# A change to a kernel

A Trainium2 kernel in raw Bass. Each change is traced through the code before it is run; then its result is given, and at the end why.

## The inputs

From the reference program:

~~~python
kernel_name = 'mk_hybrid_d2_jaxref_r8_ca6d5e'
~~~

The reference program's inputs, by name, type and shape:

~~~text
L0_attn_a_X: float32 [16, 256, 128]
L0_attn_a_W_q: float32 [128, 256]
L0_attn_a_W_k: float32 [128, 256]
L0_attn_a_W_v: float32 [128, 256]
L0_attn_a_W_o: float32 [256, 128]
L0_attn_a_lambda_q1: float32 [8, 16]
L0_attn_a_lambda_k1: float32 [8, 16]
L0_attn_a_lambda_q2: float32 [8, 16]
L0_attn_a_lambda_k2: float32 [8, 16]
L0_attn_a_rms_scale: float32 [32]
L0_attn_b_Wq: float32 [128, 128]
L0_attn_b_Wk: float32 [128, 128]
L0_attn_b_Wv: float32 [128, 128]
L0_attn_b_Wo: float32 [128, 128]
L0_ffn_gate_w: float32 [128, 8]
L0_ffn_gate_b: float32 [8]
L0_ffn_sh_w1: float32 [128, 512]
L0_ffn_sh_b1: float32 [512]
L0_ffn_sh_w2: float32 [512, 128]
L0_ffn_sh_b2: float32 [128]
L0_ffn_ew1: float32 [8, 128, 512]
L0_ffn_eb1: float32 [8, 512]
L0_ffn_ew2: float32 [8, 512, 128]
L0_ffn_eb2: float32 [8, 128]
L1_attn_a_Wq: float32 [128, 128]
L1_attn_a_bq: float32 [128]
L1_attn_a_Wk: float32 [128, 128]
L1_attn_a_bk: float32 [128]
L1_attn_a_Wv: float32 [128, 128]
L1_attn_a_bv: float32 [128]
L1_attn_b_gamma1: float32 [128]
L1_attn_b_W_in: float32 [384, 128]
L1_attn_b_conv_w: float32 [192, 1, 4]
L1_attn_b_conv_b: float32 [192]
L1_attn_b_W_gates: float32 [384, 192]
L1_attn_b_b_gates: float32 [384]
L1_attn_b_forget_base: float32 [192]
L1_attn_b_W_out: float32 [128, 192]
L1_attn_b_gamma2: float32 [128]
L1_attn_b_W_grow: float32 [512, 128]
L1_attn_b_W_shrink: float32 [128, 256]
L1_ffn_norm1_w: float32 [128]
L1_ffn_norm2_w: float32 [128]
L1_ffn_wq: float32 [128, 128]
L1_ffn_wk: float32 [128, 128]
L1_ffn_wv: float32 [128, 128]
L1_ffn_wo: float32 [128, 128]
L1_ffn_router_w: float32 [128, 8]
L1_ffn_sh_gate: float32 [128, 256]
L1_ffn_sh_up: float32 [128, 256]
L1_ffn_sh_down: float32 [256, 128]
L1_ffn_e_gate: float32 [8, 128, 256]
L1_ffn_e_up: float32 [8, 128, 256]
L1_ffn_e_down: float32 [8, 256, 128]
~~~

## The kernel

This version passes the check below. Parts that the changes do not touch are left out, as marked.

~~~python
from contextlib import ExitStack
import concourse.bass as bass
from concourse import mybir
F32 = mybir.dt.float32
F32R = mybir.dt.float32r
BF16 = mybir.dt.bfloat16
ALU = mybir.AluOpType
ACT = mybir.ActivationFunctionType
AX = mybir.AxisListType.X
P = 128
D = 128
SEQ = 256
NSEQ = 16
TPS = SEQ // P
BLK = 512
TPB = BLK // P
NBLK = NSEQ * SEQ // BLK
PAD = TPB
NT = NSEQ * TPS + 2 * PAD
E = 8
E_CONST = 2.718281828459045
BIG = 1e30
class Chain:
    def __init__(self, eng, sem, base):
        self.eng, self.sem, self.base, self.n = eng, sem, base, 0
    def __call__(self, ins):
        self.n += 1
        ins.then_inc(self.sem, 1)
        self.eng.wait_ge(self.sem, self.base + self.n)
# ... lines 30 to 32 left out
    def sb(self, name, shape, dt=F32):
        return self.ctx.enter_context(self.nc.sbuf_tensor(name, shape, dt))
    def bank(self, name, banks=1):
        return self.ctx.enter_context(self.nc.psum_tensor(name, [P, 512 * banks], F32))
    def sem(self, name):
        s = self.nc.alloc_semaphore(name)
        self.sems.append(s)
        return s
# ... lines 41 to 44 left out
def split_weights(nc, tag, parts, width):
# ... lines 46 to 51 left out
    with nc.Block() as block:
        @block.sync
        def _(sp):
            for n, (loads, _, _) in enumerate(parts):
# ... lines 56 to 62 left out
        def _(act):
            for n, (loads, high, _) in enumerate(parts):
# ... lines 65 to 67 left out
        def _(dve):
            for n, (loads, high, low) in enumerate(parts):
                dve.wait_ge(high_done, n + 1)
                dve.tensor_tensor(low, raw[:, n % RING, :], high.bitcast(F32), ALU.subtract).then_inc(low_done, 1)
    st.close()
def expert_stage(nc, tag, kind, G, w):
    X, ident, WH, WL = G["X"], G["ident"], G["WH"], G["WL"]
    gelu = kind == "gelu"
    SRC = X if gelu else G["Y"]
    EW = 1024 if gelu else 768
    CH = 4 if gelu else 2
    U = (E + 1) * CH
    R = 4 if gelu else 3
    HB = 4 if gelu else 2
# ... lines 82 to 85 left out
    sb, sem = (lambda n, s, d=F32: st.sb(f"{tag}_{n}", s, d)), (lambda n: st.sem(f"{tag}_{n}"))
# ... lines 87 to 93 left out
    xT = sb("xT", [P, BLK])
    xh = [sb(f"xh{k}", [P, BLK], F32R) for k in range(2)]
    xl = [sb(f"xl{k}", [P, BLK], F32R) for k in range(2)]
    lg, l2, o1, o2, cc, ex, sel, comb = [sb(n, [P, TPB, E]) for n in ("lg", "l2", "o1", "o2", "cc", "ex", "sel", "comb")]
    r1, r2, r3 = [sb(n, [P, TPB]) for n in ("r1", "r2", "r3")]
    rank = sb("rank", [P, TPB, E])
# ... lines 100 to 102 left out
    gwh = sb("gwh", [P, E], F32R)
    gwl = sb("gwl", [P, E], F32R)
    cTh = [sb(f"cTh{k}", [E, BLK], F32R) for k in range(2)]
    cTl = [sb(f"cTl{k}", [E, BLK], F32R) for k in range(2)]
    selr = sb("selr", [E, E, D])
# ... lines 108 to 114 stand in the diff
    gl = [sb(f"gl{k}", [P, BLK], F32R) for k in range(R)]
    if gelu:
        b1 = sb("b1", [P, (E + 1) * CH])
        b2 = sb("b2", [P, 1])
        gb = sb("gb", [P, E])
# ... lines 120 to 122 left out
    else:
        s32 = sb("s32", [P, 2, BLK])
        nw = sb("nw", [P, 1])
    hb = [st.bank(f"{tag}_hb{k}", 1 if gelu else 2) for k in range(HB)]
    outb = [st.bank(f"{tag}_out{k}") for k in range(2)]
    misc = st.bank(f"{tag}_misc")
    wbb = st.bank(f"{tag}_wbb")
    started = sem("started")
    consts_in, const_ready, split_ready = sem("consts_in"), sem("const_ready"), sem("split_ready")
    mv_ready, rstd_ready, xn_ready, xadd_done = sem("mv_ready"), sem("rstd_ready"), sem("xn_ready"), sem("xadd_done")
    xT_psum, xT32_ready, xhigh_ready, xT_ready = sem("xT_psum"), sem("xT32_ready"), sem("xhigh_ready"), sem("xT_ready")
    logits_psum, lx_ready, ex_ready, comb_ready = sem("logits_psum"), sem("lx_ready"), sem("ex_ready"), sem("comb_ready")
    combT_psum, chigh_ready, combT_ready = sem("combT_psum"), sem("chigh_ready"), sem("combT_ready")
# ... lines 136 to 141 stand in the diff
    NCONST = 4 if gelu else 2
    with nc.Block() as block:
        @block.sync
        def _(sp):
            sp.dma_start(gwr[:, :], w["gate_w"]).then_inc(consts_in, 16)
            if gelu:
# ... lines 148 to 150 left out
                sp.dma_start(gb[:, :], w["gate_b"].rearrange("(a e) -> a e", a=1).to_broadcast([P, E])).then_inc(consts_in, 16)
# ... lines 152 to 154 left out
        NCIN = 16 * (6 if gelu else 2)
        @block.gpsimd
        def _(pool):
            pool.memset(econst[:, :, :], E_CONST)
            pool.memset(epst[:, :], w["eps"])
            pool.memset(half[:, :], -0.5)
            for e in range(E):
                pool.memset(rank[:, :, e:e + 1], float(E - e))
            pool.memset(selr[:, :, :], 0.0).then_inc(const_ready, 1)
# ... lines 164 to 170 stand in the diff
                    ch(pool.tensor_tensor(rs2[:, :], mv[:, :, 1], epst[:, 0:mv.shape[1]], ALU.add))
                else:
                    ch(pool.tensor_tensor(rs[:, :], mv[:, :, 0], mv[:, :, 0], ALU.mult))
                    ch(pool.tensor_tensor(rs2[:, :], rs[:, :], mv[:, :, 1], ALU.add))
                    ch(pool.tensor_tensor(rs[:, :], rs2[:, :], epst[:, :], ALU.add))
                pool.tensor_tensor(rs[:, :], (rs2 if gelu else rs)[:, :], half[:, :], ALU.pow).then_inc(rstd_ready, 1)
                assert ch.n == NPOOL
# ... lines 178 to 191 stand in the diff
            act.wait_ge(started, 1)
            def turn(b):
                act.wait_ge(xT_psum, b + 1)
                if gelu:
                    act.activation(xT[:, :], misc[:, :], ACT.Identity).then_inc(xT32_ready, 1)
                else:
                    act.activation(xT[:, :], misc[:, :], ACT.Identity, scale=nw[:, :]).then_inc(xT32_ready, 1)
            def high(b, n):
                act.wait_ge(hid_done, b * U + n + 1 + HB)
                act.wait_ge(g_free, b * U + n + 1)
                act.activation(gh[n % R][:, :], g32[:, n % R, :], ACT.Identity).then_inc(hi_done, 1)
            def spread(b, e):
                act.wait_ge(wb_psum, b * E + e)
                act.wait_ge(out_free, b * (E + 1) + e - 1 + 2)
                act.activation(wbc[:, e % 2, :], wbb[:, :], ACT.Identity).then_inc(wb_copied, 1)
            turn(0)
            with act.Fori(0, NBLK // 2) as i:
                for p in range(2):
                    b = i * 2 + p
                    for n in range(U):
                        e, c = divmod(n, CH)
                        act.wait_ge(h_psum, b * U + n + 1)
                        if gelu:
                            act.wait_ge(g_free, b * U + n + 1)
                            act.activation(g32[:, n % R, :], hb[n % HB][:, :], ACT.Gelu_apprx_tanh, bias=b1[:, n:n + 1])
                            act.activation(gh[n % R][:, :], hb[n % HB][:, :], ACT.Gelu_apprx_tanh,
                                           bias=b1[:, n:n + 1]).then_inc(hid_done, 1)
                        else:
# ... lines 220 to 235 stand in the diff
            dve.tensor_copy(gwh[:, :], gwr[:, :])
            dve.tensor_copy(selE[:, :, :], selr[:, :, :]).then_inc(split_ready, 1)
            if gelu:
                dve.tensor_copy(eb2h[:, :], eb2r[:, :]).then_inc(split_ready, 1)
            dve.wait_ge(split_ready, 2 if gelu else 1)
            dve.tensor_tensor(gwl[:, :], gwr[:, :], gwh[:, :].bitcast(F32), ALU.subtract).then_inc(split_ready, 1)
            if gelu:
                dve.tensor_tensor(eb2l[:, :], eb2r[:, :], eb2h[:, :].bitcast(F32), ALU.subtract).then_inc(split_ready, 1)
            def stat(b):
                ch = Chain(dve, prep_chain, b * NPREP)
# ... lines 246 to 252 left out
            def norm(b):
                dve.wait_ge(rstd_ready, b + 1)
                for t in range(TPB):
                    if gelu:
                        last = dve.tensor_scalar(xn[:, t, :], SB_[:, b + 1, t, :], mv[:, t, 0:1], rs[:, t:t + 1], ALU.subtract, ALU.mult)
# ... lines 258 to 260 left out
            def split_x(b, q):
                dve.wait_ge(xT32_ready, b + 1)
                dve.tensor_copy(xh[q][:, :], xT[:, :]).then_inc(xhigh_ready, 1)
                dve.wait_ge(xhigh_ready, b + 1)
# ... lines 265 to 292 stand in the diff
                dve.wait_ge(ex_ready, b * k + 1)
                ch(dve.reduce_sum(r1[:, :], ex[:, :, :], AX))
                if gelu:
                    ch(dve.tensor_tensor(cc[:, :, :], ex[:, :, :], sel[:, :, :], ALU.mult))
                    ch(dve.reduce_sum(r2[:, :], cc[:, :, :], AX))
                    ch(dve.scalar_tensor_tensor(r3[:, :], r1[:, :], 1e-9, r2[:, :], ALU.mult, ALU.add))
                    ch(dve.reciprocal(r1[:, :], r3[:, :]))
                else:
# ... lines 301 to 312 stand in the diff
                dve.wait_ge(chigh_ready, b + 1)
                dve.tensor_tensor(cTl[q][:, :], misc[0:E, :], cTh[q][:, :].bitcast(F32), ALU.subtract).then_inc(combT_ready, 1)
            def spread(b, e):
                dve.wait_ge(wb_psum, b * E + e)
                dve.wait_ge(out_free, b * (E + 1) + e - 1 + 2)
                dve.tensor_copy(wbc[:, e % 2, :], wbb[:, :]).then_inc(wb_copied, 1)
            def combine(b, e, q):
                ob = b * (E + 1) + e
                dve.wait_ge(g_free, b * U + (e + 1) * CH + R)
                if e == 0:
                    if gelu:
                        ins = dve.tensor_scalar(acc[:, q, :], outb[(q + e) % 2][:, :], b2[:, :], None, ALU.add)
                    else:
# ... lines 326 to 336 stand in the diff
            def finish(k):
                dve.wait_ge(fin_psum, k + 1)
                if gelu:
                    dve.wait_ge(xadd_done, k + 1)
                dve.tensor_tensor(XB[:, k, :, :], XB[:, k, :, :], misc[:, :].rearrange("p (t d) -> p t d", d=D), ALU.add).then_inc(fin_done, 1)
            stat(0)
            norm(0)
# ... lines 344 to 349 stand in the diff
                    b = i * 2 + p
                    for n in range(U):
                        e, c = divmod(n, CH)
                        if gelu:
                            dve.wait_ge(hid_done, b * U + n + 1 + HB)
                            dve.tensor_tensor(gl[n % R][:, :], g32[:, n % R, :], gh[n % R][:, :].bitcast(F32), ALU.subtract).then_inc(lo_done, 1)
                            if c == 2 and e + 1 <= E:
                                spread(b, e + 1)
                            if c == 1 and e >= 1:
                                combine(b, e - 1, p)
                            at = {5: 0, 8: 1, 11: 2, 15: 3, 19: 4, 23: 5, 27: 6}.get(n)
                        else:
                            dve.wait_ge(silu_done, b * U + n + 1)
# ... lines 363 to 371 stand in the diff
                            stat(b + 1)
                        elif at == 2:
                            norm(b + 1)
                        elif at == 3:
                            split_x(b + 1, 1 - p)
                        elif at == 4:
                            route1(b + 1)
                        elif at == 5:
# ... lines 380 to 388 stand in the diff
            pe.wait_ge(split_ready, 4 if gelu else 2)
            pe.wait_ge(started, 1)
            def product(out, pairs, first=True, last=True):
                for k, (sh, sl, mh, ml) in enumerate(pairs):
                    pe.matmul(out, sh, mh, start=first and k == 0, stop=False)
# ... lines 394 to 396 left out
            def turn(b):
                pe.wait_ge(xn_ready, b + 1)
                for t in range(TPB):
                    last = pe.transpose(misc[:, t * P:(t + 1) * P], xn[:, t, :], ident[:, :])
                last.then_inc(xT_psum, 1)
            def route(b, q):
                pe.wait_ge(xT_ready, b + 1)
                for t in range(TPB):
                    c = slice(t * P, (t + 1) * P)
                    last = product(misc[:, t * E:(t + 1) * E], [(xh[q][:, c], xl[q][:, c], gwh[:, :], gwl[:, :])])
                last.then_inc(logits_psum, 1)
            def turn_comb(b):
                pe.wait_ge(comb_ready, b + 1)
                for t in range(TPB):
                    last = pe.transpose(misc[0:E, t * P:(t + 1) * P], comb[:, t, :], ident[:, :])
                last.then_inc(combT_psum, 1)
            def first(b, n, q):
                pe.wait_ge(hid_done, b * U + n + 1)
                e, c = divmod(n, CH)
                o = e * EW + c * P
                last = product(hb[n % HB][:, 0:512], [(WH[:, o:o + P], WL[:, o:o + P], xh[q][:, :], xl[q][:, :])])
                if not gelu:
                    o += CH * P
                    last = product(hb[n % HB][:, 512:1024], [(WH[:, o:o + P], WL[:, o:o + P], xh[q][:, :], xl[q][:, :])])
                last.then_inc(h_psum, 1)
            def second(b, n, q):
                e, c = divmod(n, CH)
                ob = b * (E + 1) + e
                o = outb[(q + e) % 2][:, :]
                if c == 0:
                    pe.wait_ge(out_free, ob + 1)
                pe.wait_ge(lo_done, b * U + n + 1)
                k = e * EW + (EW - CH * P) + c * P
                bias = gelu and e == 0 and c == 0
                if bias:
                    product(o, [(eb2h[:, :], eb2l[:, :], cTh[q][:, :], cTl[q][:, :])], True, False)
                last = product(o, [(WH[:, k:k + P], WL[:, k:k + P], gh[n % R][:, :], gl[n % R][:, :])],
                               c == 0 and not bias, c == CH - 1)
# ... lines 435 to 444 stand in the diff
            turn(0)
            route(0, 0)
            turn_comb(0)
            pe.wait_ge(combT_ready, 1)
            for n in range(LAG):
                first(0, n, 0)
            with pe.Fori(0, NBLK // 2) as i:
                for p in range(2):
                    b = i * 2 + p
                    for n in range(U):
                        e, c = divmod(n, CH)
                        if n + LAG < U:
                            first(b, n + LAG, p)
                        else:
                            first(b + 1, n + LAG - U, 1 - p)
# ... lines 460 to 466 stand in the diff
                            pe.wait_ge(fin_done, b + 1)
                            turn(b + 1)
                        elif at == 2:
# ... lines 470 to 476 stand in the diff
    G = {}
    G["X"] = ctx.enter_context(nc.sbuf_tensor("X", [P, NT, D], F32))
    G["Y"] = ctx.enter_context(nc.sbuf_tensor("Y", [P, NT, D], F32))
    G["ident"] = ctx.enter_context(nc.sbuf_tensor("ident", [P, P], F32))
# ... lines 481 to 537 left out
def attention_stage(nc, tag, kind, G, w):
# ... lines 539 to 557 left out
    sb, sem = (lambda n, s, d=F32: st.sb(f"{tag}_{n}", s, d)), (lambda n: st.sem(f"{tag}_{n}"))
# ... lines 559 to 571 left out
    V = [sb(f"V_{k}", [P, TPS, NV, OV]) for k in range(2)]
# ... lines 573 to 581 left out
    credit = sb("credit", [P, 16])
# ... lines 583 to 604 left out
    misc = st.bank(f"{tag}_misc")
# ... lines 606 to 615 left out
    QK = [f"QK{k}" for k in range(NTL)]
    free = [(1, 2), (1, 3)] + [(g, j) for g in (2, 3) for j in range(4)]
    at = {(0, 2): "ctxT", (0, 3): "y", (1, 0): "T"} | dict(zip(free, QK + ["V"]))
    before = ["T"] + QK + ["V", "mT"]
    order = []
    for g in range(NQ):
        order += [at[g, j] for j in range(QUAD) if (g, j) in at] + [f"mT{g}"]
    NM, N0 = len(order), len(before)
    lead = {n: k for k, n in enumerate(before)}
# ... lines 625 to 628 left out
    with nc.Block() as block:
        @block.sync
        def _(sp):
# ... lines 632 to 636 left out
            if diff:
                for k, name in enumerate(("lambda_q1", "lambda_q2", "lambda_k1", "lambda_k2")):
                    sp.dma_start(lamr[:, k, :], w[name].rearrange("h d -> (h d)").unsqueeze(0).to_broadcast([P, NV * DH])).then_inc(w_in, 16)
# ... lines 640 to 645 left out
        def _(pool):
# ... lines 647 to 658 left out
            pool.memset(credit[:, 15:16], 0.0).then_inc(c_pool, 1)
# ... lines 660 to 672 left out
            pool.memset(credit[:, 14:15], 0.0).then_inc(c_pool, 1)
# ... lines 674 to 677 left out
            def root(b):
                pool.wait_ge(mv_ready, b + 1)
                ch = Chain(pool, pool_chain, b * NROOT)
                ch(pool.tensor_tensor(rs2[:, :], mv[:, :, 1], epst[:, 0:mv.shape[1]], ALU.add))
                last = pool.tensor_tensor(rs[:, :], rs2[:, :], half[:, 0:TPS], ALU.pow)
                if full:
                    ch(last)
                    ch(pool.tensor_tensor(rs2[:, :], rs[:, :], rs[:, :], ALU.mult))
                    ch(pool.tensor_tensor(rs3[:, :], rs2[:, :], mv[:, :, 1], ALU.mult))
                    ch(pool.tensor_tensor(rs2[:, :], rs3[:, :], epsr[:, :], ALU.add))
                    last = pool.tensor_tensor(rs3[:, :], rs2[:, :], half[:, 0:TPS], ALU.pow)
                last.then_inc(rstd_ready, 1)
            def maxima(q):
                pool.wait_ge(s_free, 2 + (q + 1) * QUAD)
                pool.tensor_tensor(mh[:, :, :], mx[:, :, :], nil[:, :].rearrange("p (t j) -> p t j", t=TPS), ALU.add).then_inc(m_high, 1)
# ... lines 693 to 696 left out
                pool.tensor_tensor(padm[:, :, :, :, 3 * DH + 1], raw_m, src, ALU.subtract).then_inc(m_ready, 1)
            def head_root(k):
# ... lines 699 to 701 left out
                pool.tensor_tensor(sm2[:, :], sm[:, :], eps_dv[:, :], ALU.add).then_inc(ss_mean, 1)
# ... lines 703 to 722 left out
        def _(act):
            act.wait_ge(started, 1)
            def turned(m):
                act.wait_ge(misc_full, m + 1)
                act.activation(xT[:, :], misc[:, 0:SEQ], ACT.Identity, scale=insc[:, :] if full else 1.0).then_inc(misc_read, 1)
            def high(m, k, nqk):
                act.wait_ge(misc_full, m + 1)
                if k % 2:
                    act.activation(hi2[:, :], misc[:, :], ACT.Identity, bias=colc[:, 2:3]).then_inc(qk_high, 1)
                else:
                    act.activation(hi2[:, :], misc[:, :], ACT.Identity).then_inc(qk_high, 1)
# ... lines 734 to 748 left out
            def ctx_turned(m):
                act.wait_ge(misc_full, m + 1)
                act.activation(cT[:, :], misc[:, 0:NC * SEQ], ACT.Identity, scale=outsc[:, :] if diff else 1.0).then_inc(misc_read, 1)
# ... lines 752 to 774 left out
        def _(dve):
            for j, s in enumerate([s_free] * 2 + [t_free] * 4 + [p_free] * 4 + [o_free] * RO):
                dve.memset(credit[:, j:j + 1], 0.0).then_inc(s, 1)
# ... lines 778 to 793 left out
            dve.reduce_sum(rvec[:, :], rows[:, :, :], AX).then_inc(w_step, 1)
# ... lines 795 to 812 left out
            if diff:
                dve.tensor_tensor(lamp[:, :, :], lamr[:, 0:2, :], lamr[:, 2:4, :], ALU.mult).then_inc(w_step, 1)
                dve.wait_ge(w_step, 3)
                dve.reduce_sum(lams[:, :], lamp[:, :, :].rearrange("p a (h d) -> p (a h) d", d=DH), AX).then_inc(w_step, 1)
                dve.memset(wmap[:, :, 0:1], 1.0)
                dve.wait_ge(c_pool, 6)
                dve.tensor_tensor(lamp[:, 0, 0:NV], lame[:, NV:2 * NV], lame[:, 0:NV], ALU.subtract).then_inc(w_step, 1)
# ... lines 820 to 822 left out
            dve.memset(credit[:, 13:14], 0.0).then_inc(started, 1)
# ... lines 824 to 843 left out
            def split_x(b, m):
# ... lines 845 to 847 left out
                dve.tensor_tensor(xl[:, :], xT[:, :], xh[:, :].bitcast(F32), ALU.subtract).then_inc(xT_ready, 1)
            def stack(b, m, k, q):
                dve.wait_ge(qk_high, b * NTL + k + 1)
                n, c = k % 2, slice((k // 2) * 512, (k // 2 + 1) * 512)
                dve.scalar_tensor_tensor((KS if n else Q1)[q][:, c], hi2[:, :].bitcast(F32), colc[:, n:n + 1], misc[:, :], ALU.mult, ALU.add).then_inc(misc_read, 1)
            def top(hg, j):
                dve.wait_ge(s_psum, hg + 1)
                dve.reduce_max(mx[:, :, j], sbank[j % 2][:, :].rearrange("p (t k) -> p t k", t=TPS), AX).then_inc(s_free, 1)
            def with_max(m, g, q):
                dve.wait_ge(misc_full, m + 1)
                c = slice(g * QT * SEQ, (g + 1) * QT * SEQ)
                dve.tensor_tensor(Q2[g % 2][:, :], Q1[q][:, c].bitcast(F32), misc[:, 0:QT * SEQ], ALU.add).then_inc(misc_read, 1)
            def normalise(k):
# ... lines 861 to 863 left out
                if not diff:
                    dve.tensor_tensor(ctx[:, :, :].rearrange("p t (h d) -> p t h d", d=DV), O[:, :, :, 0:DV],
                                      rec[:, :, :].unsqueeze(3).to_broadcast([P, TPS, NMAP, DV]), ALU.mult).then_inc(ctx_ready, 1)
# ... lines 867 to 873 left out
                dve.reduce_sum(ss[:, :], T2[:, 0, :, :], AX).then_inc(ss_ready, 1)
            def normalise2(k):
                if diff:
                    dve.wait_ge(rr_ready, k + 1)
                    dve.tensor_tensor(ctx[:, :, :].rearrange("p t (h d) -> p (t h) d", d=DV), Dd[:, :, :, :].rearrange("p t h d -> p (t h) d"),
                                      rr[:, :].unsqueeze(2).to_broadcast([P, TPS * NV, DV]), ALU.mult).then_inc(ctx_ready, 1)
            def split_ctx(k, m):
# ... lines 881 to 883 left out
                dve.tensor_tensor(cTl[:, :], cT[:, :], cTh[:, :].bitcast(F32), ALU.subtract).then_inc(cT_ready, 1)
            def add_y(k, m, q):
                dve.wait_ge(misc_full, m + 1)
                y = misc[:, 0:SEQ].rearrange("p (t d) -> p t d", d=D)
                if full:
                    dve.tensor_tensor(YS[:, k + S0 - 1, :, :], y, xhat[:, q, :, :], ALU.add).then_inc(misc_read, 1)
                    dve.wait_ge(misc_read, m + 1)
                    dve.memset(credit[:, 12:13], 0.0).then_inc(y_done, 1)
                else:
                    dve.tensor_tensor(XS[:, k + S0 - 1, :, :], XS[:, k + S0 - 1, :, :], y, ALU.add).then_inc(misc_read, 1)
# ... lines 894 to 1062 left out
def single_head_stage(nc, tag, G, w):
# ... lines 1064 to 1068 left out
    sb, sem = (lambda n, s, d=F32: st.sb(f"{tag}_{n}", s, d)), (lambda n: st.sem(f"{tag}_{n}"))
# ... lines 1070 to 1076 left out
    QT, KT, V = [sb(f"QT{k}", [P, SEQ]) for k in range(2)], [sb(f"KT{k}", [P, SEQ]) for k in range(2)], [sb(f"V{k}", [P, TPS, D]) for k in range(2)]
    m, nm, rsum, rinv = sb("m", [P, TPS]), sb("nm", [P, TPS]), sb("rsum", [P, TPS]), sb("rinv", [P, TPS])
    Pm, PT = sb("Pm", [P, TPS, SEQ]), sb("PT", [P, TPS, SEQ])
    xb, qkb, vb, scb, ptb, ob = [st.bank(f"{tag}_{n}") for n in ("xb", "qkb", "vb", "scb", "ptb", "ob")]
# ... lines 1081 to 1083 left out
    with nc.Block() as block:
        @block.sync
        def _(sp):
# ... lines 1087 to 1090 left out
            sp.dma_start(bv[:, :], w["bv"].unsqueeze(0).to_broadcast([P, D])).then_inc(w_in, 16)
        @block.gpsimd
        def _(pool):
# ... lines 1094 to 1096 left out
            def root(b):
                pool.wait_ge(mv_ready, b + 1)
                pool.tensor_tensor(rs2[:, :], mv[:, :, 1], epst[:, 0:mv.shape[1]], ALU.add).then_inc(var_ready, 1)
                pool.wait_ge(var_ready, b + 1)
                pool.tensor_tensor(rs[:, :], rs2[:, :], half[:, :], ALU.pow).then_inc(rstd_ready, 1)
# ... lines 1102 to 1130 left out
        def _(dve):
# ... lines 1132 to 1147 left out
            def values(b, q):
                dve.wait_ge(v_psum, b + 1)
                dve.tensor_tensor(V[q][:, :, :], vb[:, 0:SEQ].rearrange("p (t d) -> p t d", d=D),
                                  bv[:, :].unsqueeze(1).to_broadcast([P, TPS, D]), ALU.add).then_inc(v_ready, 1)
# ... lines 1152 to 1156 left out
            with dve.Fori(0, NSEQ // 2) as i:
                for p in range(2):
                    b = i * 2 + p
                    dve.wait_ge(s_psum, b + 1)
                    dve.reduce_max(m[:, :], scb[:, :].rearrange("p (t k) -> p t k", t=TPS), AX).then_inc(m_ready, 1)
# ... lines 1162 to 1213 left out
HC = HID // 2
CONV = 4
def recurrence_in_stage(nc, tag, G, w):
# ... lines 1217 to 1222 left out
    sb, sem = (lambda n, s, d=F32: st.sb(f"{tag}_{n}", s, d)), (lambda n: st.sem(f"{tag}_{n}"))
    spare, credit = sb("spare", [P, 1]), sb("credit", [P, 2])
    epst = sb("epst", [P, 4])
    stats, mv, half = sb("stats", [P, TPB, 6]), sb("mv", [P, TPB, 2]), sb("half", [P, TPB])
    rs, r2, r3, rq = [sb(n, [P, TPB]) for n in ("rs", "r2", "r3", "rq")]
# ... lines 1228 to 1233 left out
    with nc.Block() as block:
# ... lines 1235 to 1239 left out
        def _(pool):
# ... lines 1241 to 1244 left out
            def root(b):
                pool.wait_ge(mv_ready, b + 1)
                ch = Chain(pool, pool_chain, b * 4)
                ch(pool.tensor_tensor(r2[:, :], mv[:, :, 1], epst[:, 0:mv.shape[1]], ALU.add))
                ch(pool.tensor_tensor(rs[:, :], r2[:, :], half[:, :], ALU.pow))
                ch(pool.tensor_tensor(r3[:, :], rs[:, :], rs[:, :], ALU.mult))
                ch(pool.tensor_tensor(r2[:, :], r3[:, :], mv[:, :, 1], ALU.mult))
                pool.tensor_tensor(rq[:, :], r2[:, :], half[:, :], ALU.pow).then_inc(rstd_ready, 1)
# ... lines 1253 to 1268 left out
        def _(dve):
# ... lines 1270 to 1292 left out
            for k, s in enumerate((gate_done, v_done)):
                dve.memset(credit[:, k:k + 1], 0.0).then_inc(s, 1)
# ... lines 1295 to 1318 left out
def recurrence_stage(nc, tag, G, w):
# ... lines 1320 to 1324 left out
    sb, sem = (lambda n, s, d=F32: st.sb(f"{tag}_{n}", s, d)), (lambda n: st.sem(f"{tag}_{n}"))
# ... lines 1326 to 1329 left out
    credit = sb("credit", [HC, 6])
    eps2 = sb("eps2", [HC, 1])
    ex, al, be, t1, xg, hh = [sb(n, [HC, 4 if n == "ex" else 2, BLK]) for n in ("ex", "al", "be", "t1", "xg", "hh")]
    gb = [st.bank(f"{tag}_g{k}") for k in range(4)]
    yb = st.bank(f"{tag}_y")
    w_in, prep, vc_step, vc_ready, g_psum, ex_ready, sg_step, sg_ready = [sem(n) for n in ("w_in", "prep", "vc_step", "vc_ready", "g_psum", "ex_ready", "sg_step", "sg_ready")]
    al_ready, one_ready, be_step, be_ready, xi_ready, xg_ready, h_ready, gh_ready, y_psum, y_done = [sem(n) for n in ("al_ready", "one_ready", "be_step", "be_ready", "xi_ready", "xg_ready", "h_ready", "gh_ready", "y_psum", "y_done")]
    with nc.Block() as block:
# ... lines 1338 to 1350 left out
        def _(act):
            act.wait_ge(prep, 1)
            act.activation(sp_[:, 0:2], fb[:, :], ACT.Abs).then_inc(prep, 1)
            act.wait_ge(prep, 2)
            act.activation(sp_[:, 2:4], sp_[:, 0:2], ACT.Exp, scale=-1.0).then_inc(prep, 1)
            act.wait_ge(prep, 3)
            act.activation(sp_[:, 0:2], sp_[:, 2:4], ACT.Ln, bias=eps[:, 1:2]).then_inc(prep, 1)
            with act.Fori(0, NBLK) as b:
# ... lines 1359 to 1363 left out
                last.then_inc(ex_ready, 1)
# ... lines 1365 to 1376 left out
        def _(dve):
            for k, s in enumerate((xi_ready, h_ready, ex_ready, y_psum, y_done, al_ready)):
                dve.memset(credit[:, k:k + 1], 0.0).then_inc(s, 1)
# ... lines 1380 to 1382 left out
            dve.tensor_scalar(nbg[:, :], bg[:, :], -1.0, None, ALU.mult).then_inc(prep, 1)
            dve.wait_ge(prep, 4)
            dve.tensor_scalar(ca[:, :], fb[:, :], 0.0, None, ALU.max).then_inc(vc_step, 1)
            dve.wait_ge(vc_step, 1)
            dve.tensor_tensor(ca[:, :], ca[:, :], sp_[:, 0:2], ALU.add).then_inc(vc_step, 1)
# ... lines 1388 to 1402 left out
            with dve.Fori(0, NBLK) as b:
                dve.wait_ge(xi_ready, b + 1)
                conv(b)
                dve.wait_ge(ex_ready, b + 2)
                dve.tensor_scalar(ex[:, :, :], ex[:, :, :], 1.0, None, ALU.add).then_inc(sg_step, 1)
# ... lines 1408 to 1410 left out
                dve.tensor_scalar(t1[:, :, :], t1[:, :, :], -1.0, 1.0, ALU.mult, ALU.add).then_inc(one_ready, 1)
# ... lines 1412 to 1424 left out
                dve.tensor_tensor(YB[:, b + 1, :, :], YB[:, b + 1, :, :], yb[:, :].rearrange("p (t d) -> p t d", d=D), ALU.add).then_inc(y_done, 1)
        @block.tensor
        def _(pe):
            pe.wait_ge(w_in, 96)
            with pe.Fori(0, NBLK) as b:
                pe.wait_ge(vc_ready, b + 1)
                pe.wait_ge(ex_ready, b + 1)
# ... lines 1432 to 1442 left out
def gated_mlp_stage(nc, tag, G, w):
# ... lines 1444 to 1447 left out
    sb, sem = (lambda n, s, d=F32: st.sb(f"{tag}_{n}", s, d)), (lambda n: st.sem(f"{tag}_{n}"))
    spare, credit = sb("spare", [P, 1]), sb("credit", [P, 2])
    stats, mv, half = sb("stats", [P, TPB, 6]), sb("mv", [P, TPB, 2]), sb("half", [P, TPB])
    rs, r2, r3 = [sb(n, [P, TPB]) for n in ("rs", "r2", "r3")]
# ... lines 1452 to 1454 left out
    xb, ob = st.bank(f"{tag}_xb"), st.bank(f"{tag}_ob")
# ... lines 1456 to 1458 left out
    with nc.Block() as block:
# ... lines 1460 to 1465 left out
        def _(pool):
            pool.memset(half[:, :], -0.5).then_inc(half_set, 1)
            pool.wait_ge(half_set, 1)
            def root(b):
                pool.wait_ge(mv_ready, b + 1)
                ch = Chain(pool, pool_chain, b * 2)
                ch(pool.tensor_tensor(r2[:, :], mv[:, :, 0], mv[:, :, 0], ALU.mult))
                ch(pool.tensor_tensor(r3[:, :], r2[:, :], mv[:, :, 1], ALU.add))
                pool.tensor_tensor(rs[:, :], r3[:, :], half[:, :], ALU.pow).then_inc(rstd_ready, 1)
                pool.tensor_tensor(XB[:, b + 1, :, :], XB[:, b + 1, :, :], YB[:, b + 1, :, :], ALU.add).then_inc(x_added, 1)
# ... lines 1476 to 1489 left out
        def _(dve):
# ... lines 1491 to 1509 left out
            def add(b):
                dve.wait_ge(o_psum, b + 1)
                dve.wait_ge(x_added, b + 1)
                dve.tensor_tensor(XB[:, b + 1, :, :], XB[:, b + 1, :, :], ob[:, :].rearrange("p (t d) -> p t d", d=D), ALU.add).then_inc(x_done, 1)
            for k, s in enumerate((m_ready, x_done)):
                dve.memset(credit[:, k:k + 1], 0.0).then_inc(s, 1)
# ... lines 1516 to 1590 left out
~~~

## The check

Each version is built for the chip and then run in the instruction-level simulator with its race detector on. The run must end, and the outputs must be finite and agree with the reference within bounds. A version can fail by a data race, a semaphore race, a deadlock, NaN or inf, wrong values, a read of memory that it has not written, or a refusal by the build. The simulator fills memory that was never written with NaN and refuses most reads of bytes that still belong to an earlier tile. The race detector takes semaphore waits and drains, with what follows from them, as order. Queue order serves between TensorE's matmuls and transposes, except in the row-tile case below; on another engine it does not order a compute instruction's write after an earlier compute instruction's read, whatever the distance. It also counts as data races, when nothing orders them, two engines on one PSUM bank and 32-partition quadrant, reads included; two matmuls from different row tiles of one tiling mode into one bank and quadrant; and two Pool instructions in which different Q7 cores both read or both write the same 16 partitions, the cores being counted from each operand's start partition. A wait on an engine's compute instruction covers its earlier compute instructions. Most reads of SBUF or PSUM bytes last written under another tensor's name are refused, padding included.

## Change 1, to the kernel above

~~~diff
--- before.py
+++ after.py
@@ -108,7 +108,7 @@
     selE = sb("selE", [E, E, D], F32R)
     wbc = sb("wbc", [P, 2, BLK])
     acc = sb("acc", [P, 2, BLK])
-    tmp = sb("tmp", [P, BLK])
+    tmp = sb("tmp", [P, 2, BLK])
     credit = sb("credit", [P, 16])
     g32 = sb("g32", [P, R, BLK])
     gh = [sb(f"gh{k}", [P, BLK], F32R) for k in range(R)]
@@ -136,6 +136,7 @@
     prep_chain, pool_chain = sem("prep_chain"), sem("pool_chain")
     h_psum, silu_done, hid_done, hi_done, lo_done, g_free = [sem(n) for n in ("h_psum", "silu_done", "hid_done", "hi_done", "lo_done", "g_free")]
     wb_psum, wb_copied, out_free, acc_step = [sem(n) for n in ("wb_psum", "wb_copied", "out_free", "acc_step")]
+    tmp_ready = sem("tmp_ready")
     fin_psum, fin_done = sem("fin_psum"), sem("fin_done")
     NPREP = 19 if gelu else 20
     NPOOL = 1 if gelu else 3
@@ -164,7 +165,7 @@
             pool.wait_ge(const_ready, 1)
             pool.affine_select(out=selr[:, :, :], in_=selr[:, :, :], compare_op=ALU.not_equal, fill=1.0, base=0,
                                pattern=[[-1, E], [0, D]], channel_multiplier=1).then_inc(const_ready, 1)
-            def prep(b):
+            def root(b):
                 pool.wait_ge(mv_ready, b + 1)
                 ch = Chain(pool, pool_chain, b * NPOOL)
                 if gelu:
@@ -178,14 +179,35 @@
                 if gelu:
                     pool.wait_ge(xn_ready, b + 1)
                     pool.tensor_tensor(XB[:, b + 1, :, :], XB[:, b + 1, :, :], xn[:, :, :], ALU.add).then_inc(xadd_done, 1)
+            def exponentials(b, steps):
                 k = 1 if gelu else 2
-                for j in range(k):
+                for j in steps:
                     pool.wait_ge(lx_ready, b * k + j + 1)
                     pool.tensor_tensor(ex[:, :, :], econst[:, :, :], l2[:, :, :], ALU.pow).then_inc(ex_ready, 1)
             pool.memset(spare2[:, :], 0.0).then_inc(xadd_done, 1)
-            prep(0)
-            with pool.Fori(0, NBLK) as b:
-                prep(b + 1)
+            root(0)
+            exponentials(0, range(1 if gelu else 2))
+            if gelu:
+                with pool.Fori(0, NBLK) as b:
+                    root(b + 1)
+                    exponentials(b + 1, range(1))
+                return
+            def accumulate(b, e, q):
+                pool.wait_ge(tmp_ready, b * E + e + 1)
+                pool.wait_ge(acc_step, b * E + e + 2)
+                pool.tensor_tensor(acc[:, q, :], acc[:, q, :], tmp[:, e % 2, :], ALU.add).then_inc(acc_step, 1)
+            with pool.Fori(0, NBLK // 2) as i:
+                for p in range(2):
+                    b = i * 2 + p
+                    accumulate(b - 1, E, 1 - p)
+                    root(b + 1)
+                    for e in range(1, E):
+                        accumulate(b, e, p)
+                        if e == 3:
+                            exponentials(b + 1, [0])
+                        elif e == 4:
+                            exponentials(b + 1, [1])
+            accumulate(NBLK - 1, E, 1)
         @block.scalar
         def _(act):
             act.wait_ge(consts_in, NCIN)
@@ -220,16 +242,19 @@
                             act.activation(s32[:, n % 2, :], hb[n % HB][:, 0:512], ACT.Silu).then_inc(silu_done, 1)
                             if n >= 1:
                                 high(b, n - 1)
-                            if c == 1 and e + 1 <= E:
-                                spread(b, e + 1)
-                        if n == (13 if gelu else 6):
+                            if c == 1 and e >= 1:
+                                spread(b, e)
+                        if n == (13 if gelu else 8):
                             turn(b + 1)
                     if not gelu:
                         high(b, U - 1)
         @block.vector
         def _(dve):
-            for j, s in enumerate([hid_done] * HB + [g_free] * R + [out_free] * 2 + [wb_copied, acc_step]):
+            for j, s in enumerate([hid_done] * HB + [g_free] * R + [out_free] * (2 if gelu else 1) + [wb_copied] + [acc_step] * (1 if gelu else 2)):
                 dve.memset(credit[:, j:j + 1], 0.0).then_inc(s, 1)
+            if not gelu:
+                dve.memset(outb[1][:, :], 0.0)
+                dve.memset(wbc[:, 0, :], 0.0)
             dve.memset(acc[:, :, :], 0.0).then_inc(started, 1)
             dve.wait_ge(consts_in, NCIN)
             dve.wait_ge(const_ready, 2)
@@ -265,28 +290,33 @@
                 dve.tensor_tensor(xl[q][:, :], xT[:, :], xh[q][:, :].bitcast(F32), ALU.subtract).then_inc(xT_ready, 1)
             def bc(a):
                 return a.unsqueeze(2).to_broadcast([P, TPB, E])
-            def route1(b):
-                ch = Chain(dve, prep_chain, b * NPREP + 1)
-                dve.wait_ge(logits_psum, b + 1)
-                lp = misc[:, 0:TPB * E].rearrange("p (t e) -> p t e", e=E)
-                if gelu:
-                    ch(dve.tensor_tensor(lg[:, :, :], lp, gb[:, :].unsqueeze(1).to_broadcast([P, TPB, E]), ALU.add))
-                else:
-                    ch(dve.tensor_copy(lg[:, :, :], lp))
-                ch(dve.reduce_max(r1[:, :], lg[:, :, :], AX))
-                dve.tensor_tensor(l2[:, :, :], lg[:, :, :], bc(r1[:, :]), ALU.subtract).then_inc(lx_ready, 1)
-                ch(dve.tensor_tensor(cc[:, :, :], lg[:, :, :], bc(r1[:, :]), ALU.is_equal))
-                ch(dve.tensor_tensor(o1[:, :, :], cc[:, :, :], rank[:, :, :], ALU.mult))
-                ch(dve.reduce_max(r2[:, :], o1[:, :, :], AX))
-                ch(dve.tensor_tensor(cc[:, :, :], o1[:, :, :], bc(r2[:, :]), ALU.is_equal))
-                ch(dve.scalar_tensor_tensor(o2[:, :, :], cc[:, :, :], -3e38, lg[:, :, :], ALU.mult, ALU.add))
-                ch(dve.reduce_max(r1[:, :], o2[:, :, :], AX))
-                ch(dve.tensor_tensor(o1[:, :, :], o2[:, :, :], bc(r1[:, :]), ALU.is_equal))
-                ch(dve.tensor_tensor(o2[:, :, :], o1[:, :, :], rank[:, :, :], ALU.mult))
-                ch(dve.reduce_max(r2[:, :], o2[:, :, :], AX))
-                ch(dve.tensor_tensor(o1[:, :, :], o2[:, :, :], bc(r2[:, :]), ALU.is_equal))
-                ch(dve.tensor_tensor(sel[:, :, :], o1[:, :, :], cc[:, :, :], ALU.add))
-                assert ch.n == 13
+            def route1(b, first=1, last=13):
+                if first == 1:
+                    ch = Chain(dve, prep_chain, b * NPREP + 1)
+                    dve.wait_ge(logits_psum, b + 1)
+                    lp = misc[:, 0:TPB * E].rearrange("p (t e) -> p t e", e=E)
+                    if gelu:
+                        ch(dve.tensor_tensor(lg[:, :, :], lp, gb[:, :].unsqueeze(1).to_broadcast([P, TPB, E]), ALU.add))
+                    else:
+                        ch(dve.tensor_copy(lg[:, :, :], lp))
+                    ch(dve.reduce_max(r1[:, :], lg[:, :, :], AX))
+                    dve.tensor_tensor(l2[:, :, :], lg[:, :, :], bc(r1[:, :]), ALU.subtract).then_inc(lx_ready, 1)
+                    ch(dve.tensor_tensor(cc[:, :, :], lg[:, :, :], bc(r1[:, :]), ALU.is_equal))
+                    ch(dve.tensor_tensor(o1[:, :, :], cc[:, :, :], rank[:, :, :], ALU.mult))
+                if first <= 5 and last >= 8:
+                    ch = Chain(dve, prep_chain, b * NPREP + 5)
+                    ch(dve.reduce_max(r2[:, :], o1[:, :, :], AX))
+                    ch(dve.tensor_tensor(cc[:, :, :], o1[:, :, :], bc(r2[:, :]), ALU.is_equal))
+                    ch(dve.scalar_tensor_tensor(o2[:, :, :], cc[:, :, :], -3e38, lg[:, :, :], ALU.mult, ALU.add))
+                    ch(dve.reduce_max(r1[:, :], o2[:, :, :], AX))
+                if last == 13:
+                    ch = Chain(dve, prep_chain, b * NPREP + 9)
+                    ch(dve.tensor_tensor(o1[:, :, :], o2[:, :, :], bc(r1[:, :]), ALU.is_equal))
+                    ch(dve.tensor_tensor(o2[:, :, :], o1[:, :, :], rank[:, :, :], ALU.mult))
+                    ch(dve.reduce_max(r2[:, :], o2[:, :, :], AX))
+                    ch(dve.tensor_tensor(o1[:, :, :], o2[:, :, :], bc(r2[:, :]), ALU.is_equal))
+                    ch(dve.tensor_tensor(sel[:, :, :], o1[:, :, :], cc[:, :, :], ALU.add))
+                    assert ch.n == 5
             def route2(b):
                 ch = Chain(dve, prep_chain, b * NPREP + 14)
                 k = 1 if gelu else 2
@@ -301,12 +331,18 @@
                     ch(dve.reciprocal(r2[:, :], r1[:, :]))
                     ch(dve.tensor_tensor(cc[:, :, :], ex[:, :, :], bc(r2[:, :]), ALU.mult))
                     dve.tensor_tensor(l2[:, :, :], cc[:, :, :], bc(r2[:, :]), ALU.subtract).then_inc(lx_ready, 1)
-                    dve.wait_ge(ex_ready, b * k + 2)
+                    return
+                dve.tensor_tensor(comb[:, :, :], cc[:, :, :], bc(r1[:, :]), ALU.mult).then_inc(comb_ready, 1)
+                assert ch.n == NPREP - 14
+            def route3(b):
+                if not gelu:
+                    ch = Chain(dve, prep_chain, b * NPREP + 17)
+                    dve.wait_ge(ex_ready, b * 2 + 2)
                     ch(dve.tensor_tensor(cc[:, :, :], ex[:, :, :], sel[:, :, :], ALU.mult))
                     ch(dve.reduce_sum(r2[:, :], cc[:, :, :], AX))
                     ch(dve.reciprocal(r1[:, :], r2[:, :]))
-                dve.tensor_tensor(comb[:, :, :], cc[:, :, :], bc(r1[:, :]), ALU.mult).then_inc(comb_ready, 1)
-                assert ch.n == NPREP - 14
+                    dve.tensor_tensor(comb[:, :, :], cc[:, :, :], bc(r1[:, :]), ALU.mult).then_inc(comb_ready, 1)
+                    assert ch.n == NPREP - 17
             def split_comb(b, q):
                 dve.wait_ge(combT_psum, b + 1)
                 dve.tensor_copy(cTh[q][:, :], misc[0:E, :]).then_inc(chigh_ready, 1)
@@ -326,11 +362,15 @@
                         ins = dve.tensor_copy(acc[:, q, :], outb[(q + e) % 2][:, :])
                     ins.then_inc(out_free, 1)
                 else:
-                    dve.wait_ge(acc_step, b * E + e)
+                    dve.wait_ge(acc_step, b * E + e + (0 if gelu else 1))
                     dve.wait_ge(wb_copied, b * E + e + 1)
-                    dve.tensor_tensor(tmp[:, :], outb[(q + e) % 2][:, :], wbc[:, e % 2, :], ALU.mult).then_inc(out_free, 1)
+                    dve.tensor_tensor(tmp[:, e % 2, :], outb[(q + e) % 2][:, :], wbc[:, e % 2, :], ALU.mult).then_inc(out_free, 1)
+                    if not gelu:
+                        dve.wait_ge(out_free, ob + 1 + 2)
+                        dve.memset(credit[:, 14:15], 0.0).then_inc(tmp_ready, 1)
+                        return
                     dve.wait_ge(out_free, ob + 1 + 2)
-                    dve.tensor_tensor(acc[:, q, :], acc[:, q, :], tmp[:, :], ALU.add).then_inc(acc_step, 1)
+                    dve.tensor_tensor(acc[:, q, :], acc[:, q, :], tmp[:, e % 2, :], ALU.add).then_inc(acc_step, 1)
             def low(b, n):
                 dve.wait_ge(hi_done, b * U + n + 1)
                 dve.tensor_tensor(gl[n % R][:, :], g32[:, n % R, :], gh[n % R][:, :].bitcast(F32), ALU.subtract).then_inc(lo_done, 1)
@@ -344,6 +384,7 @@
             split_x(0, 0)
             route1(0)
             route2(0)
+            route3(0)
             split_comb(0, 0)
             with dve.Fori(0, NBLK // 2) as i:
                 for p in range(2):
@@ -363,9 +404,11 @@
                             dve.tensor_tensor(g32[:, n % R, :], s32[:, n % 2, :], hb[n % HB][:, 512:1024], ALU.mult).then_inc(hid_done, 1)
                             if n >= 1:
                                 low(b, n - 1)
-                            if c == 1 and e >= 1:
-                                combine(b, e - 1, p)
-                            at = {2: 0, 3: 1, 5: 2, 7: 3, 9: 4, 10: 5, 13: 6}.get(n)
+                            if n == 1:
+                                combine(b - 1, E, 1 - p)
+                            elif c == 0 and e >= 2:
+                                combine(b, e - 2, p)
+                            at = {4: 0, 2: 1, 5: 2, 8: 3, 10: 7, 11: 8, 12: 9, 13: 5, 16: 10}.get(n)
                         if at == 0:
                             finish(b)
                         elif at == 1:
@@ -380,9 +423,22 @@
                             route2(b + 1)
                         elif at == 6:
                             split_comb(b + 1, 1 - p)
-                    if not gelu:
+                        elif at == 7:
+                            route1(b + 1, 1, 4)
+                        elif at == 8:
+                            route1(b + 1, 5, 8)
+                        elif at == 9:
+                            route1(b + 1, 9, 13)
+                        elif at == 10:
+                            route3(b + 1)
+                    if gelu:
+                        combine(b, E, p)
+                    else:
                         low(b, U - 1)
-                    combine(b, E, p)
+                        combine(b, E - 1, p)
+                        split_comb(b + 1, 1 - p)
+            if not gelu:
+                combine(NBLK - 1, E, 1)
             finish(NBLK)
         @block.tensor
         def _(pe):
@@ -435,10 +491,12 @@
                 last.then_inc(g_free, 1)
             def spread(b, e, q):
                 pe.wait_ge(wb_copied, b * E + e)
+                if e == 1 and not gelu:
+                    pe.wait_ge(combT_ready, b + 1)
                 pe.matmul(wbb[:, :], selE[:, e - 1, :], cTh[q][:, :], start=True, stop=False)
                 pe.matmul(wbb[:, :], selE[:, e - 1, :], cTl[q][:, :], start=False, stop=True).then_inc(wb_psum, 1)
             def finish(k, q):
-                pe.wait_ge(acc_step, k * E + 1)
+                pe.wait_ge(acc_step, k * E + (1 if gelu else 3))
                 for t in range(TPB):
                     last = pe.transpose(misc[:, t * P:(t + 1) * P], acc[:, q, t * P:(t + 1) * P], ident[:, :])
                 last.then_inc(fin_psum, 1)
@@ -460,7 +518,7 @@
                         second(b, n, p)
                         if c == (1 if gelu else 0) and e + 1 <= E:
                             spread(b, e + 1, p)
-                        at = ({4: 0, 12: 1, 17: 2, 25: 3} if gelu else {1: 0, 5: 1, 8: 2, 12: 3}).get(n)
+                        at = ({4: 0, 12: 1, 17: 2, 25: 3} if gelu else {2: 0, 5: 1, 7: 2, 15: 3}).get(n)
                         if at == 0:
                             finish(b, 1 - p)
                         elif at == 1:
@@ -470,7 +528,8 @@
                             route(b + 1, 1 - p)
                         elif at == 3:
                             turn_comb(b + 1)
-                    pe.wait_ge(combT_ready, b + 2)
+                    if gelu:
+                        pe.wait_ge(combT_ready, b + 2)
             finish(NBLK, 1)
     st.close()
 def make_globals(nc, ctx):
~~~

### Trace

1. Hunks in order.
   - `tmp` gains two slots (+2 KiB per partition).
   - New semaphore `tmp_ready`.
   - Pool `prep` is split into `root` and `exponentials`. The non-gelu Pool loop gains `accumulate` on `acc`, `tmp`, `acc_step`.
   - ACT: non-gelu `spread` moves to expert `e`, and `turn(b+1)` moves from n=6 to n=8.
   - DVE credits: non-gelu has one `out_free` and two `acc_step`. `outb[1]` and `wbc[:, 0]` are zeroed.
   - `route1` is cut in three; `route2`/`route3` split on `prep_chain`.
   - `combine` hands its add to Pool.
   - DVE calls `route3(0)`; its schedule changes, and `combine(b-1, E)` and `split_comb` move.
   - PE: `combT_ready` wait moves into `spread`, the `finish` threshold is 3, `at` is new, the end-of-block wait is gelu only.

2. Space and gelu. One 2 KiB growth; the full total cannot be formed. `root` then `exponentials(b, range(1))` equals the old `prep`. Gelu `route1` runs 4+4+5=13 chain steps, `route2` runs 5 = 19-14, `route3` does nothing. Credits are unchanged at 4+4+2+1+1. Gelu closes.

3. Non-gelu constants: CH=2, U=18, R=3, HB=2, NBLK=8. `prep_chain`: `stat` takes 1; `route1` from base 1 takes 4 (to 5), base 5 takes 4 (to 9), base 9 takes 5 (to 14). `route2` has reduce_sum, reciprocal, multiply (to 17), and `route3` has three (to 20 = NPREP). The arguments (1,4), (5,8), (9,13) each select exactly one part; the default selects all. Closes.

4. `out_free`: credit 1, then `combine(-1, 8, 1)` makes 2. After `combine(b,e)` the value is 9b+e+3 = ob+3, exactly its own `ob + 1 + 2` wait. PE `second(0,0)` needs 1 (the credit). `second(0,2)` on `outb[1]` needs 2, after the dummy combine has read it. In general `second(b,2e)` needs 9b+e+1, which is `combine(b,e-2)`, the last reader of that bank. No bank overlap.

5. Are the dummy's inputs written? `combine(-1,8,1)` reads `outb[(1+8)%2]`=`outb[1]` and `wbc[:,0]`, both memset by DVE under those names; fp32 memset into PSUM is legal for VectorE. The Trainium skill says DVE order alone does not make a same-engine read safe. `dve.wait_ge(split_ready, 1)` follows on a later DVE instruction, so it covers the memsets. Its waits: `g_free` -18+18+3=3 (credits), `acc_step` 1, `wb_copied` 1. All met. The product is zero and `acc[1]` is zero, so the pad block receives zero.

6. `acc_step` and `tmp_ready`. `accumulate(-1,8)` needs `tmp_ready` 1 and `acc_step` 2, then makes 3. After `accumulate(b,e)` the count is 8b+e+3. Its wait 8b+e+2 is the previous accumulate, so `acc` is ordered within Pool. `combine(b,e)` waits 8b+e+1, i.e. `accumulate(b,e-2)`, the last reader of `tmp[e%2]`; at e=1 that is (b-1,7), slot 1, and at e=2 it is (b-1,8), slot 0. `tmp_ready` after `combine(b,e)` is 8b+e+1, matching. It sits on a memset behind the `out_free` wait, so the product has landed. `credit[:,14]` rewrites are separated by the same waits, and the initial credits use columns 0 to 8.

7. Can `combine(b,0)`, which has no `acc_step` wait, overwrite `acc[q]` too early? The last Pool access was `accumulate(b-2,8)`. At n=1, `combine(b-1,8)` already waited 8b+1, i.e. `accumulate(b-1,6)`. PE's transpose of that slot was waited for by DVE `finish(b-1)` through `fin_psum`. Closed.

8. PE `finish(b)` needs 8b+3 = `accumulate(b-1,8)`; the final one needs 67 = 3+56+8. Correct, and the credits are ordered before all Pool increments by Pool's wait for 2, so no foreign increment meets a wait.

9. `wbc`/`wbb`: ACT `spread(b,e)` waits 9b+e+1, i.e. `combine(b,e-2)`. `combine(b,e)` waits `wb_copied` 8b+e+1, that very spread. PE `spread(b,e)` waits the previous copy. For ACT's first increment `out_free` 2 is needed, so the dummy's `wb_copied` wait can be met only by the credit.

10. Deadlock, a middle block. The value of `LAG` is in left-out lines; HB=2 suggests two.
   - PE n=0 `spread(b,1)` needs `split_comb(b)`, at the end of DVE's preceding block. ACT n=3 copies it once DVE n=1 has run `combine(b-1,8)`. PE n=2 `spread(b,2)` needs that copy, and `first(b,3)` was issued at n=1.
   - PE n=2 `finish` precedes DVE n=4 `finish`.
   - DVE n=2 `stat` feeds Pool `root`, which sits after `accumulate(b-1,8)` and before `accumulate(b,1)`. DVE n=5 `norm` feeds PE n=5 `turn`; ACT n=8 reads it; DVE n=8 `split_x` releases PE n=7 `route`. `first(b,8)` went out at n=6, so DVE reaches n=8; `combine(b,2)` there needs seconds through 5 only.
   - DVE n=10: `combine(b,3)`, then `route1` part one. Pool: `accumulate(b,3)`, exp 0, `accumulate(b,4)` (combine at n=12), exp 1 (lx from `route2` at n=13). `route2` needs only exp 0. `combine(b,5)` at n=14 needs `accumulate(b,3)`. No cycle.
   - PE n=15 `turn_comb` waits `route3` at DVE n=16. `first(b,16)`, `first(b,17)` and `second(b,15)` precede it, and `low(15)` comes earlier in DVE n=16. `combine(b,6)` there needs seconds through 13 and `accumulate(b,4)`. Closes.
   - Block end: `low(17)`, `combine(b,7)` (seconds through 15, `accumulate(b,5)`), `split_comb`.
   With LAG=1, `first` at PE n=2, 7, 15 still precedes the blocking call.

11. `misc` after the removed PE wait: `split_comb(b+1)` reads `misc`, next written by `finish` at n=2. `spread(b+1,1)` at n=0 waits `combT_ready` b+2 in that numbering, so it is ordered. After the last block there is no spread; `finish(NBLK,1)` waits `acc_step` 67, reached through `accumulate(7,8)`, `tmp_ready`, `combine(7,8)`, which follows the last `split_comb` on DVE. Closed transitively.

12. Router buffers: `l2` rewritten in `route2` after `ex_ready`; `ex` rewritten by exp 1 after `lx_ready`; `r2`, `cc` rewritten in `route3` after `ex_ready`, which implies the `l2` instruction finished. `cTh[1-p]` is rewritten after `combine(b-1,8)`, whose chain includes that slot's last PE spread. All ordered.

13. Pool operands `acc` and `tmp` are SBUF, full 128 partitions, so every core stays on its own rows and no PSUM is touched. Negative b-1 on the first trip gives waits 1, 2, 3, not negative.

14. Weighing: no fault found. The riskiest new access is Pool's add into `acc` against the DVE copy and the PE transpose; `combine`'s `acc_step` wait, `tmp_ready` and `k * E + 3` close it. Residual risk is in left-out lines such as `LAG`. Forecast: it passes.

Verdict before the run: it passes the check (chance of passing: 88 in 100).

### Result

The version passed the check.

## Why change 1 passed

A near version failed with a data race:

~~~text
RaceCondition: Single-core race (core 0)
READ(F3_acc) without proper synchronization with prior op WRITE(F3_acc) which is Pool instruction #1051, but this READ is only synchronized with Pool instructions through #1050.
Prior Instruction I-11159 :  PL TensorTensor wait:S[F3_tmp_ready]>=R[Pool_tmp_11156] out=[dt.float32@F3_acc_set:[[1024, 128], [1, 512]]] in=[dt.float32@F3_acc_set:[[1024, 128], [1, 512]], dt.float32@F3_tmp_set+512:[[1024, 128], [1, 512]]] op=AluOpType.add  update:S[F3_acc_step]++1
[cut]
~~~

From that version to this one:

~~~diff
--- before.py
+++ after.py
@@ -195,4 +195,5 @@
             def accumulate(b, e, q):
                 pool.wait_ge(tmp_ready, b * E + e + 1)
+                pool.wait_ge(acc_step, b * E + e + 2)
                 pool.tensor_tensor(acc[:, q, :], acc[:, q, :], tmp[:, e % 2, :], ALU.add).then_inc(acc_step, 1)
             with pool.Fori(0, NBLK // 2) as i:
~~~

The new Pool adds into `acc[:, q, :]` form a read-modify-write chain: within a block, each `accumulate(b, e, q)` after the first reads what the previous one wrote. This is where the change could most easily have broken. The line that holds it is `pool.wait_ge(acc_step, b * E + e + 2)`.

Two credits come from `[acc_step] * (1 if gelu else 2)`, and each add increments once, so after `accumulate(b, e)` the count is 8b+e+3. The next add waits for exactly that number, so the previous write has completed.

Without the line, only `tmp_ready` at 8b+e+1 remains. Through `combine`'s DVE wait on the adds' count, `dve.wait_ge(acc_step, b * E + e + (0 if gelu else 1))`, that reaches `accumulate(b, e-2)`, one add short of the needed `accumulate(b, e-1)`. The near version's message fits this: a READ of `F3_acc` needs Pool instruction #1051 but is synchronized through #1050. The reading instruction is cut from the message. The add it prints takes slot 1 of `tmp`, so `e` is odd, and the next instruction to read that `acc` slot is the following Pool add. The prior instruction it prints is a Pool add that waits on `F3_tmp_ready` alone.

The deciding rule is the check's: waits and drains make order, and Pool queue order does not. The skill page on GPSIMD warns of stale reads between consecutive Pool instructions when a different core wrote the partitions. Here both operands start at partition 0, so each core rereads its own rows; harm on a chip is unclear, not run.

The trace in hindsight. The forecast was right. Step 6 decided it: "Its wait 8b+e+2 is the previous accumulate, so `acc` is ordered within Pool", the line the near version lacks. Step 14 named Pool's add as the riskiest access, but against the DVE copy and PE transpose, not against Pool's own preceding add. Step 1's "gains two slots" is loose, since `tmp` goes from one slot to two, which is the +2 KiB it gives. Step 10 guessed at `LAG`, whose value is left out, and step 2 could not form the space total; the pass settles both for the simulator and build.

To carry over. When an accumulation moves to Pool, check that a wait or an explicit drain puts each add behind the completion of the add before it; a wait on its other input may reach only an older add.
